# A change to a kernel

A Trainium2 kernel in raw Bass. Each change is traced through the code before it is run; then its result is given, and at the end why.

## The inputs

The reference program's inputs, by name, type and shape:

~~~text
L0_attn_x: float32 [2, 1024, 128]
L0_attn_norm_w: float32 [128]
L0_attn_Wq: float32 [128, 128]
L0_attn_Wk: float32 [128, 128]
L0_attn_Wv: float32 [128, 128]
L0_attn_Wqf: float32 [8, 16]
L0_attn_Wkf: float32 [8, 16]
L0_attn_Wout: float32 [256, 128]
L0_ffn_Wgate: float32 [128, 8]
L0_ffn_bgate: float32 [8]
L0_ffn_W1: float32 [8, 128, 256]
L0_ffn_b1: float32 [8, 256]
L0_ffn_W2: float32 [8, 128, 256]
L0_ffn_b2: float32 [8, 256]
L0_ffn_Wg: float32 [8, 256, 256]
L0_ffn_bg: float32 [8, 256]
L0_ffn_Wl: float32 [8, 256, 256]
L0_ffn_bl: float32 [8, 256]
L0_ffn_W3: float32 [8, 256, 128]
L0_ffn_b3: float32 [8, 128]
~~~

## The kernel

This version passes the check below. Parts that the changes do not touch are left out, as marked.

~~~python
from contextlib import ExitStack
import numpy as np
import concourse.bass as bass
from concourse import mybir
ALU = mybir.AluOpType
ACT = mybir.ActivationFunctionType
AX = mybir.AxisListType
F32 = mybir.dt.float32
BF16 = mybir.dt.bfloat16
B, T, D = 2, 1024, 128
H, HD = 16, 8
WINDOW = 64
CH = 128
NC = B * T // CH
GC = 4
NG = NC // GC
GT = GC * CH
UNITS = 4
UD = HD + 1
NF = UD * (UD + 1) // 2
FS = 48
SLOTW = 288
PR = 2 * FS
# ... lines 24 to 30 left out
E, F = 8, 256
TOPK = 2
N = B * T
REGION = N + CH
ROW = D + 2 * E
NT = TOPK * N // CH + E - 1
MORE = NT - E
# ... lines 38 to 87 left out
def build(nc, ins, con, out):
    with ExitStack() as ctx:
        sb = lambda n, s, d=F32: ctx.enter_context(nc.sbuf_tensor(n, s, d))
        sem = lambda n: ctx.enter_context(nc.semaphore(n))
# ... lines 92 to 96 left out
        ident = sb("ident", [128, 128])
# ... lines 98 to 120 left out
        hT = sb("hT", [D, WINDOW + N])
        kv_tok = sb("kv_tok", [CH, NC, 3, D])
        rest = sb("rest", [D, 3, GT])
        w12_ = sb("w12", [D, E * 2 * F])
        wgl_ = sb("wgl", [128, E * 2 * 2 * F])
# ... lines 126 to 133 left out
        phik = sb("phik", [CH, 2, H, FS])
        v1 = sb("v1", [CH, 2, 2, 2, SLOTW])
# ... lines 136 to 153 left out
        bgate = sb("bgate", [128, E])
        iota8 = sb("iota8", [128, E])
        tokid = sb("tokid", [CH, NC])
        before = sb("before", [128, 128], BF16)
# ... lines 158 to 178 left out
        table = sb("table", [1, 2, MORE], mybir.dt.int32)
        counts_i = sb("counts_i", [1, E], mybir.dt.int32)
        ntile_i = sb("ntile_i", [1, E], mybir.dt.int32)
        ntile = sb("ntile", [1, E])
        ends = sb("ends", [1, E])
        tmpt = sb("tmpt", [1, 4, MORE])
        cmp8 = sb("cmp8", [1, 2, MORE, E])
# ... lines 186 to 206 stand in the diff
        res = [ks_[:].rearrange("p a w h t -> p (a w h t)").bitcast(F32)[:, 2048 * k:2048 * (k + 1)].rearrange("p (c d) -> p c d", c=NC) for k in range(2)]
        ps = ctx.enter_context(nc.psum_tensor("ps", [128, 8, 512], F32))
        SQ, ST, A, OUT0, OUT1, PHI, KV, TR = range(8)
        i_in, n_in, w_in, f_in, c_in, r_in, s_in = (sem(n) for n in ("i_in", "n_in", "w_in", "f_in", "c_in", "r_in", "s_in"))
        x_in = [sem(f"x_in{g}") for g in range(NG)]
        zeroed = sem("zeroed")
        wstep, wstep_c = sem("wstep"), sem("wstep_c")
        mv_ready, ve_ready, pow_ready, rb_ready, h_ready = (sem(n) for n in ("mv_ready", "ve_ready", "pow_ready", "rb_ready", "h_ready"))
        hps_ready, hT_ready = sem("hps_ready"), sem("hT_ready")
        proj_ready, part0, rest1, part1, part2 = (sem(n) for n in ("proj_ready", "part0", "rest1", "part1", "part2"))
        kv_proj, kv_even, kv_odd = sem("kv_proj"), sem("kv_even"), sem("kv_odd")
        parts_out = [sem(f"parts_out{g}") for g in range(NG)]
        keys0_in, keys1_in, win_in, lin_in = ([sem(f"{n}{p}") for p in range(2)] for n in ("keys0_in", "keys1_in", "win_in", "lin_in"))
        sq_ready, max_done, nh_done, mneg_ready = sem("sq_ready"), sem("max_done"), sem("nh_done"), sem("mneg_ready")
        a_ready, square_done, amask_ready = sem("a_ready"), sem("square_done"), sem("amask_ready")
        phi_ready, phisq_done, inter_done = sem("phi_ready"), sem("phisq_done"), sem("inter_done")
        us, ut_done, v1_ready, phik_ready, cross_ready, kv_ready, state_done, state_zeroed = (sem(n) for n in ("us", "ut_done", "v1_ready", "phik_ready", "cross_ready", "kv_ready", "state_done", "state_zeroed"))
        st_ready, exp_done, out_ready, evac_done = sem("st_ready"), sem("exp_done"), sem("out_ready"), sem("evac_done")
        t_out, t_cat, cat_copied, wout_ready = (sem(n) for n in ("t_out", "t_cat", "cat_copied", "wout_ready"))
        den_ready, rec_ready, att_ready = (sem(n) for n in ("den_ready", "rec_ready", "att_ready"))
        xaffine, xh_ready, x1_ready, st2_done, mv2_ready, ve2_ready, rstd2_ready, h2_ready = (
            sem(n) for n in ("xaffine", "xh_ready", "x1_ready", "st2_done", "mv2_ready", "ve2_ready", "rstd2_ready", "h2_ready"))
        done = sem("done")
        settled = sem("settled")
        xin_ready = [sem(f"xin_ready{k}") for k in range(4)]
        y_out = [sem(f"y_out{k}") for k in range(4)]
        (r_logit, r_top, r_idx, r_idxf, r_oh, r_member, r_gap, r_egap, r_ws, r_w, r_w2, r_tmp, r_row, r_place, r_placed, r_slotf, r_slot,
         r_count, pos_ready, staged, scattered) = tuple(sem(n) for n in (
# ... lines 235 to 248 stand in the diff
        def values16(tile, lo, hi):
# ... lines 250 to 262 stand in the diff
                    return t
                if t not in known:
                    if t == E:
                        engine.wait_ge(table_ready, 1)
# ... lines 267 to 280 stand in the diff
        def part_of(g, t, part):
            if t == 1:
                return kp[:, part, bass.ds(g * GT + WINDOW, GT)]
            return qa[:, t // 2, part, bass.ds(g * GT, GT)]
        def pad_regions(engine):
            engine.wait_ge(tail_ready, 1)
            for e in range(E):
                row = engine.value_load(tail_i[0:1, e:e + 1], min_val=0, max_val=E * REGION - CH)
                engine.dma_start(routed[bass.ds(row, CH), :], padrows[:]).then_inc(padded, 16)
        block = ctx.enter_context(nc.Block())
        @block.sync
        def _(sp):
# ... lines 293 to 303 left out
            def router_in():
# ... lines 305 to 307 left out
                sp.dma_start(wout[:, 0, :], ins["Wout"][0:D, :]).then_inc(r_in, 16)
                sp.dma_start(wout[:, 1, :], ins["Wout"][D:2 * D, :]).then_inc(r_in, 16)
                sp.dma_start(wgate[:], ins["Wgate"]).then_inc(r_in, 16)
                sp.dma_start(bgate[:], ins["bgate"].rearrange("(a e) -> a e", a=1).to_broadcast([128, E])).then_inc(r_in, 16)
            def write_parts(g):
                sp.wait_ge(part2, 3 * (g + 1))
                for p in range(3):
                    sp.dma_start(qa_parts[p, :, :, :, g * GT:(g + 1) * GT].rearrange("d a h t -> h d a t"),
                                 qa[:, :, p, g * GT:(g + 1) * GT]).then_inc(parts_out[g], 16)
                    lo = WINDOW + g * GT if g else 0
                    sp.dma_start(k_parts[2 - p, :, :, lo:WINDOW + (g + 1) * GT].rearrange("d h t -> h d t"),
                                 kp[:, p, lo:WINDOW + (g + 1) * GT]).then_inc(parts_out[g], 16)
# ... lines 320 to 323 left out
            def load_keys(c, p, w, landed):
                for s, qp, kpp, n in RUNS:
                    lo = c * CH + w * WINDOW
                    sp.dma_start(ks[HD * s:HD * (s + n), p, w],
                                 k_parts[kpp:kpp + n, :, :, lo:lo + CH].rearrange("s d h t -> (s d) h t")).then_inc(landed, 16)
# ... lines 329 to 351 left out
            sp.wait_ge(r_in, 16 * N_R)
            sp.dma_start(routed[0:E * REGION, :].rearrange("(e r) w -> r e w", e=E)[0:CH],
                         padrows[:].rearrange("p (a w) -> p a w", a=1).to_broadcast([CH, E, ROW])).then_inc(first_padded, 16)
            for g in range(1, NG):
                sp.wait_ge(parts_out[g], 16 * WRITES)
# ... lines 357 to 386 stand in the diff
            sp.wait_ge(table_ready, 1)
            sp.wait_ge(padded, 16 * (E + 1))
            for j in range(E, NT):
                load_tile(j, j % 4)
            for k in range(4):
                sp.wait_ge(y_out[k], 16 * ((NT - k + 3) // 4))
            for g in range(NG):
                for k in range(2):
                    lo = k * N + g * GT
                    sp.dma_start(res[k][:, g * GC:(g + 1) * GC], results[lo:lo + GT, :].rearrange("(c p) d -> p c d", p=CH)).then_inc(res_in[g], 16)
# ... lines 397 to 401 left out
        def _(pe):
            mm = nc.tensor.matmul
            def weights_folded():
                pe.wait_ge(f_in, 16 * N_F)
                mm(ps[:, KV, 0:D], wfeat[:, 0, :], wfeat[:, 1, :], start=True, stop=True).then_inc(wstep, 1)
                pe.wait_ge(wstep_c, 1)
                mm(ps[:, PHI, 0:D], wqT[:], mblk[:], start=True, stop=True).then_inc(wstep, 1)
# ... lines 409 to 415 left out
            def group(g, last):
                pe.wait_ge(hT_ready, g + 1)
                if not g:
                    pe.wait_ge(w_in, 16 * N_W)
                for t, w in enumerate((wq[:], wkv[:, 0, :], wa[:])):
# ... lines 421 to 425 left out
                    mm(ps[:, SQ + t, :], w, hT[:, bass.ds(g * GT + WINDOW, GT)], start=True, stop=True).then_inc(proj_ready, 1)
                if not last:
                    transposes(g + 1)
                for cc in range(GC):
                    bank, lo = OUT0 + cc % 2, g * GT + cc * CH
# ... lines 431 to 443 left out
            pe.wait_ge(c_in, 16 * N_C)
            def positions(r):
                pe.wait_ge(r_member, r + 1)
                mm(ps[:, TR, 384:384 + E], before[:], member[:], start=True, stop=True)
                mm(ps[:, TR, 392:392 + E], ones[:], member[:], start=True, stop=True).then_inc(pos_ready, 1)
            def post(c, u, p):
                has = [0 <= c - k < NC for k in range(4)]
                if c == 1 and u == 0:
                    pe.wait_ge(r_in, 16 * N_R)
# ... lines 453 to 493 left out
            def window_scores(n, u, p, i):
# ... lines 495 to 499 left out
                j, hf = u // 2, u % 2
# ... lines 501 to 506 left out
            def linear_scores(n, u, p):
                if u == 0:
                    pe.wait_ge(lin_in[p], QUARTER * (n // (2 * UNITS) + 1))
                    pe.wait_ge(keys1_in[p], QUARTER * (n // (2 * UNITS) + 1))
                if not isinstance(n, int) or n:
                    pe.wait_ge(square_done, n)
                for g in range(4):
                    t = mm(ps[:, A, g * CH:(g + 1) * CH], ks[:, p, 1, 4 * u + g, :], as_[:, p, 4 * u + g, :], start=True, stop=True)
                t.then_inc(a_ready, 1)
                if u % 2 == 0:
                    if n:
                        pe.wait_ge(phisq_done, n // 2)
                    for r in range(2):
                        t = mm(ps[0:PR, PHI, :], sums[:, r, :], as_[:, p, 4 * (u + r):4 * (u + r) + 4, :], start=r == 0, stop=r == 1)
                    t.then_inc(phi_ready, 1)
            def chunk(c, p, i):
                later, kf = folded(c)
# ... lines 524 to 529 stand in the diff
                        window_scores(n + 1, 0, 1 - p, i + p)
                    if c and u:
                        post(c, u, p)
                    pe.wait_ge(mneg_ready, n + 1)
                    if n:
                        pe.wait_ge(exp_done, n)
                    for hh in range(8):
                        h = 8 * hf + hh
                        mm(ps[:, ST, hh * WINDOW:(hh + 1) * WINDOW], ks[:, p, j, h, :], qs[:, p, h, j * WINDOW:(j + 1) * WINDOW],
                           start=(hh == 0), stop=False, skip_group_check=True)
                    for pr in range(4):
                        for part in range(2):
                            t = mm(ps[:, ST, pr * CH:(pr + 1) * CH], mneg[:, u % 2, part, pr:pr + 1].to_broadcast([128, 128]), identb[:],
                                   start=False, stop=(part == 1), skip_group_check=True)
# ... lines 544 to 565 stand in the diff
                        if pair > 1:
                            pe.wait_ge(evac_done, pair - 1)
                        if c % (T // CH):
                            pe.wait_ge(state_done, 2 * folded(c - 1)[1] + j + 1)
                        elif c:
                            pe.wait_ge(state_zeroed, 1)
                        for g in range(4):
                            t = mm(ps[32 * g:32 * g + 32, bank, 0:CH], state[:, c % 2, j, 32 * g:32 * g + 32], phiq[:, pair % 2, g, :],
                                   start=True, stop=False, skip_group_check=True)
                        t.then_inc(inter_done, 1)
                    pe.wait_ge(amask_ready, n + 1)
# ... lines 577 to 582 stand in the diff
                        at = CH + hf * WINDOW
                        t = mm(ps[32 * g:32 * g + 32, bank, at:at + WINDOW], slot32(v1[:, p, j], 8 * hf + hh),
                               pmat[:, u % 2, hh, :], start=False, stop=True, skip_group_check=True)
                    t.then_inc(out_ready, 1)
            window_scores(0, 0, 0, 0)
            linear_scores(0, 0, 0)
            for c in range(NC):
                chunk(c, c % 2, c // 2)
            for c in range(NC, NC + 2):
                for u in range(UNITS):
# ... lines 593 to 645 stand in the diff
            act.dma_start(ident[:], con["ident"]).then_inc(i_in, 16)
            act.dma_start(norm_w[:], ins["norm_w"].rearrange("(d a) -> d a", a=1)).then_inc(n_in, 16)
            for dst, src in ((wq[:], ins["Wq"]), (wkv[:, 0, :], ins["Wk"]), (wkv[:, 1, :], ins["Wv"])):
                act.dma_start(dst, src).then_inc(w_in, 16)
            act.wait_ge(n_in, 16)
            def normed(g):
                act.wait_ge(hps_ready, g + 1)
                a_(hT[:, bass.ds(g * GT + WINDOW, GT)], ps[:, TR, :], ACT.Copy, scale=norm_w[:, 0:1]).then_inc(hT_ready, 1)
            def group(g, last):
                for t in range(3):
                    if not g and t == 2:
                        act.wait_ge(wstep, 2)
                        nc.scalar.mul(wa[:], ps[:, PHI, 0:D], 0.5).then_inc(wstep_c, 1)
                    act.wait_ge(proj_ready, 3 * g + t + 1)
                    a_(part_of(g, t, 0), ps[:, SQ + t, :], ACT.Copy, scale=float(HD) ** -0.5 if t == 0 else 1.0).then_inc(part0, 1)
                for t in range(3):
                    act.wait_ge(rest1, 3 * g + t + 1)
                    nc.scalar.copy(part_of(g, t, 1), rest[:, t, :]).then_inc(part1, 1)
                if not last:
                    normed(g + 1)
                for cc in range(0, GC, 2):
                    act.wait_ge(kv_proj, g * GC + cc + 1)
                    nc.scalar.copy(kv_tok[:, g * GC + cc].rearrange("p w d -> p (w d)"), ps[:, OUT0, 0:3 * D]).then_inc(kv_even, 1)
# ... lines 669 to 671 left out
            def gap_exp(r):
                act.wait_ge(r_gap, r + 1)
                a_(egap[:], gap[:], ACT.Exp).then_inc(r_egap, 1)
            def post(c, u):
# ... lines 676 to 678 left out
                if u == 0 and has[1]:
                    if c > 1:
                        act.wait_ge(x1_ready, c - 1)
                    a_(xh[:], x_all[:, c - 1, :], ACT.Identity, scale=xscale[:, c - 1:c], bias=xbias[:, c - 1:c]).then_inc(xh_ready, 1)
                if u == 1 and (has[1] or has[2]):
                    lo, hi = (0 if has[1] else 2), (3 if has[2] else 2)
                    act.wait_ge(t_cat, c)
                    nc.scalar.copy(catT[:, lo:hi].rearrange("p k t -> p (k t)"), ps[:, TR, lo * CH:hi * CH]).then_inc(cat_copied, 1)
                if u == 3 and has[2] and c >= NC:
                    gap_exp(c - 2)
            def squares(n, u):
# ... lines 690 to 692 left out
                a_(amat[:, u % 2].rearrange("p g t -> p (g t)"), ps[:, A, :], ACT.Square).then_inc(square_done, 1)
                if u % 2 == 0:
                    act.wait_ge(phi_ready, n // 2 + 1)
                    a_(phiq[:, n // 2 % 2].rearrange("p g t -> p (g t)"), ps[0:PR, PHI, :], ACT.Square).then_inc(phisq_done, 1)
            def chunk(c, p):
                for u in range(UNITS):
# ... lines 699 to 703 left out
                    a_(pmat[:, u % 2].rearrange("p g t -> p (g t)"), ps[:, ST, :], ACT.Exp).then_inc(exp_done, 1)
                    if c < NC - 1 or u < 3:
                        squares(n + 1, (u + 1) % 4)
                    if u % 2:
# ... lines 708 to 711 left out
                        nc.scalar.copy(linT[:, p, a, :], ps[:, bank, 0:CH])
                        nc.scalar.copy(winT[:, p, :, a * WINDOW:(a + 1) * WINDOW],
                                       ps[:, bank, CH:2 * CH].rearrange("p (k t) -> p k t", k=2)).then_inc(evac_done, 1)
            act.wait_ge(xaffine, 1)
            squares(0, 0)
            for c in range(NC):
                chunk(c, c % 2)
# ... lines 719 to 751 stand in the diff
            v = nc.vector
            v.memset(hT[:, 0:WINDOW], 0.0).then_inc(settled, 1)
            var = mv[:, :, 1]
            def statistics(g):
                at = slice(g * GC, (g + 1) * GC)
# ... lines 757 to 765 left out
                v.tensor_scalar(vareps[:, 1, at], var[:, at], 1.0 + EPS_RMS, EPS_RMS * EPS_LN, ALU.mult, ALU.add).then_inc(ve_ready, 1)
            def residual_affine():
                dve.wait_ge(pow_ready, NG + 1)
                v.scalar_tensor_tensor(out=xbias[:], in0=mv[:, :, 0], scalar=-1.0, in1=rstd[:], op0=ALU.mult, op1=ALU.mult)
                v.tensor_scalar(xscale[:], rstd[:], 1.0, None, ALU.add).then_inc(xaffine, 1)
            def weights_masked():
                dve.wait_ge(f_in, 16 * N_F)
                dve.wait_ge(wstep, 1)
                v.tensor_tensor(mblk[:], ps[:, KV, 0:D], blockdiag[:], ALU.mult).then_inc(wstep_c, 1)
            def key_features(c, p):
                later, kf = folded(c)
# ... lines 777 to 781 left out
                if later:
                    if kf:
                        dve.wait_ge(cross_ready, kf)
                        dve.wait_ge(phik_ready, kf)
# ... lines 786 to 789 left out
                t.then_inc(v1_ready, 1)
                if later:
                    dve.wait_ge(us, kf * 2 + 1)
                    v.tensor_reduce(usum[:], u_tok[:], AX.X, ALU.add).then_inc(us, 1)
                    dve.wait_ge(us, kf * 2 + 2)
                    v.scalar_tensor_tensor(out=ut[:], in0=u_tok[:], scalar=2.0, in1=usum[:].to_broadcast([CH, H, UD]),
                                           op0=ALU.mult, op1=ALU.subtract).then_inc(ut_done, 1)
                    dve.wait_ge(ut_done, kf + 1)
                    v.tensor_tensor(phik[:, p, :, 0:UD], ut[:], u_tok[:], ALU.mult).then_inc(phik_ready, 1)
            def rows(g):
# ... lines 800 to 802 left out
                for cc in range(GC):
                    at = g * GC + cc
                    t = v.tensor_scalar(h_tok[:, cc, :], x_all[:, at, :], mv[:, at, 0:1], rboth[:, at:at + 1], ALU.subtract, ALU.mult)
                t.then_inc(h_ready, 1)
            def group(g, last):
                if not last:
                    rows(g + 1)
                for t in range(3):
# ... lines 811 to 815 left out
                    v.scalar_tensor_tensor(out=rest[:, t, :], in0=ps[:, SQ + t, :], scalar=float(HD) ** -0.5 if t == 0 else 1.0,
                                           in1=part_of(g, t, 0), op0=ALU.mult, op1=ALU.subtract).then_inc(rest1, 1)
# ... lines 818 to 938 left out
            def maxima(n, b, between=None):
# ... lines 940 to 942 left out
                v.tensor_reduce(mrow[:], ps[:, SQ, :].rearrange("p (a k) -> p a k", k=CH), AX.X, ALU.max).then_inc(max_done, 1)
# ... lines 944 to 948 left out
                v.tensor_scalar(mneg[:, b, 0], mrow[:], -1.0, None, ALU.mult).then_inc(nh_done, 1)
                dve.wait_ge(nh_done, n + 1)
                v.scalar_tensor_tensor(out=mneg[:, b, 1], in0=mrow[:], scalar=-1.0, in1=mneg[:, b, 0],
                                       op0=ALU.mult, op1=ALU.subtract).then_inc(mneg_ready, 1)
            def chunk(c, p, i):
                later, kf = folded(c)
                for u in range(UNITS):
                    n = c * UNITS + u
                    def next_state():
# ... lines 958 to 960 left out
                        dve.wait_ge(kv_ready, UNITS * kf + u + 1)
# ... lines 962 to 964 left out
                        v.tensor_tensor(grf(state[:, (c + 1) % 2, a])[:, :, :, 0:UD], grf(ps[0:PR, KV, 8 * a * UD:8 * (a + 1) * UD]),
                                        grf(statemask[:]), ALU.mult).then_inc(state_done, 1)
# ... lines 967 to 984 left out
            v.scalar_tensor_tensor(out=tail_i[:], in0=region0[0:1, :], scalar=float(CH), in1=count[0:1, :],
                                   op0=ALU.add, op1=ALU.max).then_inc(tail_ready, 1)
# ... lines 987 to 991 left out
            link(v.tensor_tensor_scan(ends[:], ntile[:], ntile[:], 0.0, ALU.add, ALU.bypass))
# ... lines 993 to 996 left out
            link(v.tensor_reduce(tmpt[:, 1], cmp8[:, 0], AX.X, ALU.add))
            link(v.tensor_tensor(cmp8[:, 1], cmp8[:, 0], e3(ntile[:]), ALU.mult))
            link(v.tensor_reduce(tmpt[:, 2], cmp8[:, 1], AX.X, ALU.add))
            link(v.tensor_tensor(tmpt[:, 0], tmpt[:, 0], tmpt[:, 2], ALU.subtract))
            link(v.tensor_scalar(tmpt[:, 0], tmpt[:, 0], float(CH), float(CH), ALU.mult, ALU.add))
# ... lines 1002 to 1050 stand in the diff
                v.tensor_tensor(res[0][:, at], res[0][:, at], res[1][:, at], ALU.add).then_inc(res_sum, 1)
                dve.wait_ge(res_sum, g + 1)
                v.tensor_tensor(x_all[:, at], x_all[:, at], res[0][:, at], ALU.add).then_inc(out_sum, 1)
        @block.gpsimd
        def _(pool):
            q = nc.gpsimd
            q.memset(minus_half[:], -0.5).then_inc(zeroed, 1)
            q.memset(v1[:], 0.0).then_inc(zeroed, 1)
            q.memset(kp[:, :, 0:WINDOW], 0.0).then_inc(zeroed, 1)
            pool.wait_ge(zeroed, 3)
            q.memset(values16(v1[:].rearrange("p k w a x -> p (k w a) x"), HD, UD), 1.0).then_inc(zeroed, 1)
            for g in range(NG):
                at = slice(g * GC, (g + 1) * GC)
                pool.wait_ge(ve_ready, g + 1)
                q.tensor_tensor(rboth[:, at], vareps[:, 1, at], minus_half[:, at], ALU.pow).then_inc(pow_ready, 1)
                if g == 0:
                    q.memset(state[:], 0.0).then_inc(zeroed, 1)
                    q.memset(phik[:], 0.0).then_inc(zeroed, 1)
                    q.memset(u_tok[:, :, 0:1], 1.0).then_inc(zeroed, 1)
            for g in range(NG):
                for t in range(1, 3):
                    pool.wait_ge(part1, 3 * g + t + 1)
                    q.tensor_tensor(part_of(g, t, 2), rest[:, t, :], part_of(g, t, 1), ALU.subtract).then_inc(part2, 1)
                if g == 0:
                    q.tensor_scalar(vareps[:, 0, :], mv[:, :, 1], EPS_LN, None, ALU.add).then_inc(rb_ready, 1)
                    pool.wait_ge(rb_ready, 1)
                    q.tensor_tensor(rstd[:], vareps[:, 0, :], minus_half[:], ALU.pow).then_inc(pow_ready, 1)
            def cross_products(c, p, part):
                if part == 0:
                    pool.wait_ge(us, folded(c)[1] * 2 + 1)
                at = UD
# ... lines 1082 to 1086 left out
                if part:
                    t.then_inc(cross_ready, 1)
            def scatter(b, k):
                q.indirect_dma_start(routed, bass.IndirectOffsetOnAxis(slot[:, b, k:k + 1], 0), routed_row[:, b, :], None).then_inc(scattered[b], 16)
# ... lines 1091 to 1119 left out
            def chunk(c, p, i):
                for u in range(UNITS):
# ... lines 1122 to 1127 left out
                    if u == 0 and c == T // CH - 1:
# ... lines 1129 to 1132 left out
            cross_products(0, 0, 0)
            cross_products(0, 0, 1)
            for c in range(NC):
                chunk(c, c % 2, c // 2)
# ... lines 1137 to 1151 stand in the diff
    arrays = {k: np.ascontiguousarray(inputs[v]) for k, v in _NAMES.items()}
    arrays["WqT"] = np.ascontiguousarray(np.transpose(inputs["L0_attn_Wq"]))
# ... lines 1154 to 1159 stand in the diff
    for group, aps, pre in ((arrays, ins, "in_"), (con, cin, "const_")):
        for k, a in group.items():
            feed[pre + k] = a
            aps[k] = nc.dram_tensor(pre + k, a.shape, mybir.dt.from_np(a.dtype), kind="ExternalInput").ap()
    out = nc.dram_tensor("out", (B, T, D), F32, kind="ExternalOutput").ap()
    build(nc, ins, cin, out)
    r = _run(nc, [feed], core_ids=[0])
    return r.results[0]["out"]
~~~

## The check

Each version is built for the chip and then run in the instruction-level simulator with its race detector on. The run must end, and the outputs must be finite and agree with the reference within bounds. A version can fail by a data race, a semaphore race, a deadlock, NaN or inf, wrong values, a read of memory that it has not written, or a refusal by the build. The simulator fills memory that was never written with NaN and refuses most reads of bytes that still belong to an earlier tile.

## Change 1, to the kernel above

~~~diff
--- before.py
+++ after.py
@@ -186,21 +186,18 @@
         tail_i = sb("tail_i", [1, E], mybir.dt.int32)
         w12 = w12_[:].rearrange("p (e f) -> p e f", e=E)
         wgl = wgl_[:].rearrange("p (e k f) -> p e k f", e=E, k=2)
-        b12 = sb("b12", [128, E, 2 * F])
         b3 = sb("b3", [128, E, D])
+        w3 = sb("w3", [128, E, 2, D])
+        biasT = sb("biasT", [128, E, 8])
+        bcol = sb("bcol", [128, 4, 8])
         late0 = kv_tok[:].rearrange("p c w d -> p (c w d)")
-        bgl = late0[:, 0:E * 2 * F].rearrange("p (e f) -> p e f", e=E)
-        w3 = late0[:, E * 2 * F:E * 2 * F + E * 2 * D].rearrange("p (e k d) -> p e k d", e=E, k=2)
-        x12, glb = (hT[:, o:o + 1024].rearrange("p (a f) -> p a f", a=2) for o in (0, 1024))
+        wb12 = late0[:, 0:8 * F].rearrange("p (a f) -> p a f", a=4)
+        wbgl = late0[:, 8 * F:16 * F].rearrange("p (a k f) -> p a k f", a=2, k=2)
         late2 = qas_[:].rearrange("p a w h t -> p (a w h t)").bitcast(F32)
-        z = late2[:, 0:512].rearrange("p (a f) -> p a f", a=2)
-        og = late2[:, 512:1024].rearrange("p (a f) -> p a f", a=2)
-        oT = late2[:, 1024:1536].rearrange("p (a k t) -> p a k t", a=2, k=2)
-        sg = late2[:, 1536:2048].rearrange("p (a f) -> p a f", a=2)
-        yw = late2[:, 2048:2560].rearrange("p (a d) -> p a d", a=4)
-        late3 = rest[:].rearrange("p c t -> p (c t)")
-        zxT = late3[:, 0:768].rearrange("p (a k t) -> p a k t", a=2, k=3)
-        yb = late3[:, 768:1024].rearrange("p (a d) -> p a d", a=2)
+        xT = late2[:, 0:256].rearrange("p (a t) -> p a t", a=2)
+        x2, z, sg, o = (late2[:, b:b + 512].rearrange("p (a h t) -> p a h t", a=2, h=2) for b in (512, 1024, 1536, 2048))
+        yw = late2[:, 2560:3072].rearrange("p (a d) -> p a d", a=4)
+        yb = late2[:, 3072:3328].rearrange("p (a d) -> p a d", a=2)
         xin = sb("xin", [CH, 4, ROW])
         mweight = sb("mweight", [CH, 4])
         mrowid = sb("mrowid", [CH, 4], mybir.dt.uint32)
@@ -235,14 +232,15 @@
              "r_logit", "r_top", "r_idx", "r_idxf", "r_oh", "r_member", "r_gap", "r_egap", "r_ws", "r_w", "r_w2", "r_tmp", "r_row", "r_place",
              "r_placed", "r_slotf", "r_slot", "r_count", "pos_ready", "staged")) + ([sem("scattered0"), sem("scattered1")],)
         tab, tail_ready, table_ready, padded, first_padded = sem("tab"), sem("tail_ready"), sem("table_ready"), sem("padded"), sem("first_padded")
-        e_in, b_in = sem("e_in"), sem("b_in")
-        (tzx_ready, zx_copied, x12_ready, x12_added, z_ready, meta_copied, gl_ready, gl_added, silu_done, o_ready, to_ready,
-         oT_copied, y_ready, y_added, y_weighted) = (sem(n) for n in (
-             "tzx_ready", "zx_copied", "x12_ready", "x12_added", "z_ready", "meta_copied", "gl_ready", "gl_added",
-             "silu_done", "o_ready", "to_ready", "oT_copied", "y_ready", "y_added", "y_weighted"))
+        e_in = sem("e_in")
+        wb12_in, wbgl_ready = [sem(f"wb12_in{k}") for k in range(4)], sem("wbgl_ready")
+        (tx_ready, xT_copied, bcol_ready, x2_ready, x1w_ready, x2_added, z_ready, meta_copied, g_ready, l_ready, silu_done, o_ready,
+         y_ready, y_added, y_weighted) = (sem(n) for n in (
+             "tx_ready", "xT_copied", "bcol_ready", "x2_ready", "x1w_ready", "x2_added", "z_ready", "meta_copied", "g_ready", "l_ready",
+             "silu_done", "o_ready", "y_ready", "y_added", "y_weighted"))
         res_in = [sem(f"res_in{g}") for g in range(NG)]
         res_sum, out_sum = sem("res_sum"), sem("out_sum")
-        TZX, X12, Y, TO, GL = SQ, ST, A, PHI, OUT0
+        TX, X2, X1, G, L, Y = SQ, ST, A, OUT0, OUT1, PHI
         def slot32(tile, h):
             lo = 128 * (h // 4 % 2) + 32 * (h % 4)
             return tile[:, h // 8, lo:lo + 32]
@@ -250,13 +248,6 @@
             return tile.rearrange("p a (r x) -> p a r x", r=2)[:, :, :, 0:128].rearrange("p a r (g f) -> p a r g f", f=32)[:, :, :, :, lo:hi]
         def folded(c):
             return c % (T // CH) != T // CH - 1, c - c // (T // CH)
-        def settle(engine):
-            engine.wait_ge(settled, 1)
-        def computed(engine, value):
-            if not isinstance(value, int):
-                value = engine.snap(engine.to_reg(value))
-            settle(engine)
-            return value
         def run_steps(engine, step, places=()):
             def expert_of(t):
                 if t < E:
@@ -267,14 +258,14 @@
                     known[t] = engine.value_load(table[0:1, 0, t - E:t - E + 1], min_val=0, max_val=E - 1)
                 return known[t]
             known = {}
-            for j in range(-2, NT + 2):
+            for j in range(-2, NT + 1):
                 for d in places:
                     if 0 <= j + d < NT:
                         expert_of(j + d)
                 step(j, j % 4, lambda d: (j + d) // 4, lambda d: expert_of(j + d))
                 known.pop(j - 3, None)
         x_dram = ins["x"].rearrange("b (c p) d -> p (b c) d", p=CH)
-        N_W, N_F, N_C, N_R = 3, 4, 4, 12
+        N_W, N_F, N_C, N_R, N_E = 3, 4, 4, 12, 10
         WRITES = 6
         QUARTER = 16 * len(RUNS)
         split = lambda n: ins[n].rearrange("(a e) f -> a e f", a=1).to_broadcast([128, E, ins[n].shape[1]])
@@ -357,30 +348,33 @@
             pieces = [(w12[:, :, 0:F], ins["W1"].rearrange("e d f -> d e f"), e_in), (w12[:, :, F:], ins["W2"].rearrange("e d f -> d e f"), e_in)] + [
                 (wgl[:, :, k, lo:lo + F], ins[n][:, k * 128:(k + 1) * 128, :].rearrange("e d f -> d e f"), e_in)
                 for k in range(2) for lo, n in ((0, "Wg"), (F, "Wl"))] + [
-                (b12[:, :, 0:F], split("b1"), b_in), (b12[:, :, F:], split("b2"), b_in), (b3[:], split("b3"), b_in)]
+                (w3[:, :, k, :], ins["W3"][:, k * 128:(k + 1) * 128, :].rearrange("e d f -> d e f"), e_in) for k in range(2)] + [
+                (b3[:], split("b3"), e_in), (biasT[:], ins["biasT"].rearrange("p (e c) -> p e c", e=E), e_in)]
             for c in range(2, NC):
                 load_stack(c)
                 for dst, src, got in pieces[c - 3:c - 2] if c >= 3 else ():
                     sp.dma_start(dst, src).then_inc(got, 16)
-            sp.wait_ge(v1_ready, NC)
-            sp.dma_start(bgl[:, :, 0:F], split("bg")).then_inc(b_in, 16)
-            sp.dma_start(bgl[:, :, F:], split("bl")).then_inc(b_in, 16)
-            for k in range(2):
-                sp.dma_start(w3[:, :, k, :], ins["W3"][:, k * 128:(k + 1) * 128, :].rearrange("e d f -> d e f")).then_inc(b_in, 16)
             sp.dma_start(routed[E * REGION:E * REGION + CH, :], padrows[:]).then_inc(padded, 16)
             for p in range(2):
                 sp.wait_ge(scattered[p], 16 * NC)
             def load_tile(j, k):
                 if j >= 4:
-                    sp.wait_ge(tzx_ready, j - 1)
+                    sp.wait_ge(tx_ready, j - 3)
                     sp.wait_ge(meta_copied, j - 3)
                 if j < E:
                     row = j * REGION
                 else:
                     row = sp.value_load(table[0:1, 1, j - E:j - E + 1], min_val=0, max_val=E * REGION)
                 sp.dma_start(xin[:, k, :], routed[bass.ds(row, CH), :]).then_inc(xin_ready[k], 16)
+                if j >= E:
+                    if j >= E + 4:
+                        sp.wait_ge(x1w_ready, j - 3)
+                    e = sp.value_load(table[0:1, 0, j - E:j - E + 1], min_val=0, max_val=E - 1)
+                    sp.dma_start(wb12[:, k, :], w12[:, bass.ds(e, 1), :].rearrange("p a f -> p (a f)")).then_inc(wb12_in[k], 16)
             for j in range(4):
                 load_tile(j, j)
+            sp.wait_ge(e_in, 16 * N_E)
+            sp.wait_ge(v1_ready, NC)
             pad_regions(sp)
             for j in range(4, E):
                 load_tile(j, j % 4)
@@ -524,6 +518,18 @@
                 for u in range(UNITS):
                     n = c * UNITS + u
                     j, hf, pair = u // 2, u % 2, n // 2
+                    pe.wait_ge(v1_ready, c + 1)
+                    if later:
+                        pe.wait_ge(phik_ready, kf + 1)
+                        pe.wait_ge(cross_ready, kf + 1)
+                        if u % 2 == 0 and (kf or u):
+                            pe.wait_ge(state_done, 2 * kf + j)
+                        for g in range(2 * hf, 2 * hf + 2):
+                            at = 4 * j + g
+                            t = mm(ps[0:PR, KV, 2 * at * UD:2 * (at + 1) * UD], phik[:, p, 2 * at:2 * at + 2, :].rearrange("p h f -> p (h f)"),
+                                   v1[:, p, 1, j, :].rearrange("p (r x) -> p r x", r=2)[:, :, 32 * g:32 * g + UD],
+                                   start=c % (T // CH) == 0 and at == 0, stop=True, skip_group_check=True)
+                        t.then_inc(kv_ready, 1)
                     if u < 3:
                         window_scores(n + 1, u + 1, p, i)
                     elif c < NC - 1:
@@ -544,22 +550,6 @@
                     t.then_inc(st_ready, 1)
                     if c and u == 0:
                         post(c, u, p)
-                    if u < 3:
-                        linear_scores(n + 1, u + 1, p)
-                    elif c < NC - 1:
-                        linear_scores(n + 1, 0, 1 - p)
-                    pe.wait_ge(v1_ready, c + 1)
-                    if later:
-                        pe.wait_ge(phik_ready, kf + 1)
-                        pe.wait_ge(cross_ready, kf + 1)
-                        if u % 2 == 0 and (kf or u):
-                            pe.wait_ge(state_done, 2 * kf + j)
-                        for g in range(2 * hf, 2 * hf + 2):
-                            at = 4 * j + g
-                            t = mm(ps[0:PR, KV, 2 * at * UD:2 * (at + 1) * UD], phik[:, p, 2 * at:2 * at + 2, :].rearrange("p h f -> p (h f)"),
-                                   v1[:, p, 1, j, :].rearrange("p (r x) -> p r x", r=2)[:, :, 32 * g:32 * g + UD],
-                                   start=c % (T // CH) == 0 and at == 0, stop=True, skip_group_check=True)
-                        t.then_inc(kv_ready, 1)
                     bank = OUT0 + pair % 2
                     if u % 2 == 0:
                         pe.wait_ge(phisq_done, pair + 1)
@@ -577,6 +567,10 @@
                     for g in range(4):
                         mm(ps[32 * g:32 * g + 32, bank, 0:CH], slot32(v1[:, p, 1], 4 * u + g), amat[:, u % 2, g, :],
                            start=False, stop=True, skip_group_check=True)
+                    if u < 3:
+                        linear_scores(n + 1, u + 1, p)
+                    elif c < NC - 1:
+                        linear_scores(n + 1, 0, 1 - p)
                     pe.wait_ge(exp_done, n + 1)
                     for hh in range(8):
                         g, r = hh % 4, hh // 4
@@ -593,53 +587,59 @@
                     post(c, u, c % 2)
             pe.wait_ge(x1_ready, NC)
             pe.wait_ge(r_count, NC)
-            pe.wait_ge(e_in, 16 * 6)
-            pe.wait_ge(b_in, 16 * 7)
-            def rhs(ap):
+            pe.wait_ge(e_in, 16 * N_E)
+            def flat(ap):
                 return ap.rearrange("p a f -> p (a f)")
             def step(j, k, turn, expert):
-                static = isinstance(j, int)
-                on = lambda d: not static or 0 <= j + d < NT
-                if (on(0) or on(2)) and not (static and j == -2):
-                    pe.wait_ge(zx_copied, j + 2)
-                if on(0):
-                    pe.wait_ge(z_ready, j + 1)
-                    for s in range(2):
-                        t = nc.tensor.transpose(ps[:, TZX, s * CH:(s + 1) * CH], z[:, k % 2, s * CH:(s + 1) * CH], ident[:])
+                on = lambda d: 0 <= j + d < NT
+                half = lambda h: slice(h * 128, (h + 1) * 128)
+                if on(1):
+                    q = (k + 1) % 2
+                    w = w12[:, j + 1, :] if j + 1 < E else wb12[:, (k + 1) % 4, :]
+                    if j + 1 >= E:
+                        pe.wait_ge(wb12_in[(k + 1) % 4], 16 * ((j + 1 - E) // 4 + 1))
+                    pe.wait_ge(xT_copied, j + 2)
+                    if j >= 0:
+                        pe.wait_ge(z_ready, 2 * (j + 1))
+                    for h in range(2):
+                        t = mm(ps[:, X2, half(h)], w[:, F + h * 128:F + (h + 1) * 128], xT[:, q, :], start=True, stop=True)
+                    t.then_inc(x2_ready, 1)
+                    for h in range(2):
+                        t = mm(ps[:, X1, half(h)], w[:, half(h)], xT[:, q, :], start=True, stop=True)
+                    t.then_inc(x1w_ready, 1)
+                if on(-1):
+                    e, q = expert(-1), (k + 1) % 2
+                    pe.wait_ge(o_ready, 2 * j)
+                    if j > 1:
+                        pe.wait_ge(y_added, j - 1)
+                    for h in range(2):
+                        t = mm(ps[:, Y, 0:D], o[:, q, h, :], flat(w3[:, bass.ds(e, 1), h, :]), start=(h == 0), stop=(h == 1))
+                    t.then_inc(y_ready, 1)
                 if on(2):
                     pe.wait_ge(xin_ready[(k + 2) % 4], 16 * (turn(2) + 1))
-                    t = nc.tensor.transpose(ps[:, TZX, 2 * CH:3 * CH], xin[:, (k + 2) % 4, 0:D], ident[:])
-                if on(0) or on(2):
-                    t.then_inc(tzx_ready, 1)
-                if on(1):
-                    pe.wait_ge(zx_copied, computed(pe, j + 2))
-                    if not static or j >= 0:
-                        pe.wait_ge(x12_added, computed(pe, j + 1))
-                    mm(ps[:, X12, :], zxT[:, (k + 1) % 2, 2, :], rhs(w12[:, bass.ds(expert(1), 1), :]), start=True, stop=True).then_inc(x12_ready, 1)
-                if on(-2):
-                    pe.wait_ge(oT_copied, computed(pe, j - 1))
-                    if not static or j > 2:
-                        pe.wait_ge(y_added, computed(pe, j - 2))
-                    e = expert(-2)
-                    for s in range(2):
-                        t = mm(ps[:, Y, 0:D], oT[:, k % 2, s, :], rhs(w3[:, bass.ds(e, 1), s, :]), start=(s == 0), stop=(s == 1))
-                    t.then_inc(y_ready, 1)
+                    if j > -2:
+                        pe.wait_ge(xT_copied, j + 2)
+                    nc.tensor.transpose(ps[:, TX, 0:CH], xin[:, (k + 2) % 4, 0:D], ident[:]).then_inc(tx_ready, 1)
                 if on(0):
-                    pe.wait_ge(zx_copied, computed(pe, j + 3))
-                    if not static or j > 0:
-                        pe.wait_ge(gl_added, computed(pe, j))
-                    e = expert(0)
-                    for s in range(2):
-                        t = mm(ps[:, GL, :], zxT[:, k % 2, s, :], rhs(wgl[:, bass.ds(e, 1), s, :]), start=(s == 0), stop=(s == 1))
-                    t.then_inc(gl_ready, 1)
-                if on(-1):
-                    pe.wait_ge(o_ready, j)
-                    if not static or j > 1:
-                        pe.wait_ge(oT_copied, j - 1)
-                    for s in range(2):
-                        t = nc.tensor.transpose(ps[:, TO, s * CH:(s + 1) * CH], og[:, (k + 1) % 2, s * CH:(s + 1) * CH], ident[:])
-                    t.then_inc(to_ready, 1)
-            run_steps(pe, step, (-2, 0, 1))
+                    q = k % 2
+                    w = wgl[:, j] if j < E else wbgl[:, q]
+                    if j >= E:
+                        pe.wait_ge(wbgl_ready, j - E + 1)
+                    pe.wait_ge(z_ready, 2 * (j + 1))
+                    if j:
+                        pe.wait_ge(silu_done, 2 * j)
+                    for h in range(2):
+                        for r in range(2):
+                            t = mm(ps[:, G, half(h)], w[:, r, half(h)], z[:, q, r, :], start=(r == 0), stop=(r == 1))
+                        t.then_inc(g_ready, 1)
+                    if j:
+                        pe.wait_ge(o_ready, 2 * j)
+                    for h in range(2):
+                        for r in range(2):
+                            t = mm(ps[:, L, half(h)], w[:, r, F + h * 128:F + (h + 1) * 128], z[:, q, r, :],
+                                   start=(r == 0), stop=(r == 1))
+                        t.then_inc(l_ready, 1)
+            run_steps(pe, step, (0,))
         @block.scalar
         def _(act):
             a_ = nc.scalar.activation
@@ -719,33 +719,34 @@
             for c in range(NC, NC + 2):
                 for u in range(UNITS):
                     post(c, u)
+            act.wait_ge(e_in, 16 * N_E)
             def step(j, k, turn, expert):
-                static = isinstance(j, int)
-                on = lambda d: not static or 0 <= j + d < NT
-                if on(-2):
-                    act.wait_ge(to_ready, j - 1)
-                    if not static or j > 3:
-                        act.wait_ge(y_ready, j - 3)
-                    nc.scalar.copy(oT[:, k % 2].rearrange("p a t -> p (a t)"), ps[:, TO, 0:F]).then_inc(oT_copied, 1)
-                if on(0) or on(2):
-                    act.wait_ge(tzx_ready, j + 3)
-                    if not static or j > -1:
-                        act.wait_ge(x12_ready, j + 1)
-                    if not static or j > 1:
-                        act.wait_ge(gl_ready, j - 1)
-                    lo, hi = (0 if on(0) else 2), (3 if on(2) else 2)
-                    nc.scalar.copy(zxT[:, k % 2, lo:hi, :].rearrange("p k t -> p (k t)"), ps[:, TZX, lo * CH:hi * CH]).then_inc(zx_copied, 1)
+                on = lambda d: 0 <= j + d < NT
+                half = lambda h: slice(h * 128, (h + 1) * 128)
+                if on(1):
+                    m, q = (k + 1) % 4, (k + 1) % 2
+                    act.wait_ge(bcol_ready, j + 2)
+                    act.wait_ge(x2_ready, j + 2)
+                    for h in range(2):
+                        a_(x2[:, q, h, :], ps[:, X2, half(h)], ACT.Identity, bias=bcol[:, m, h:h + 1]).then_inc(x2_added, 1)
+                if on(2):
+                    act.wait_ge(tx_ready, j + 3)
+                    if j >= 0:
+                        act.wait_ge(x1w_ready, j + 1)
+                    nc.scalar.copy(xT[:, k % 2, :], ps[:, TX, 0:CH]).then_inc(xT_copied, 1)
                 if on(-1):
-                    act.wait_ge(gl_added, j)
-                    if not static or j > 2:
-                        act.wait_ge(o_ready, j - 2)
-                    a_(sg[:, (k + 1) % 2, :], glb[:, (k + 1) % 2, 0:F], ACT.Silu).then_inc(silu_done, 1)
-                if on(-2):
-                    act.wait_ge(y_added, j - 1)
-                    act.wait_ge(meta_copied, j - 1)
-                    if not static or j >= 6:
-                        act.wait_ge(y_out[(k + 2) % 4], 16 * turn(-2))
-                    a_(yw[:, (k + 2) % 4, :], yb[:, k % 2, :], ACT.Copy, scale=mweight[:, (k + 2) % 4:(k + 2) % 4 + 1]).then_inc(y_weighted, 1)
+                    m = (k + 3) % 4
+                    act.wait_ge(y_added, j)
+                    act.wait_ge(meta_copied, j)
+                    if j >= 5:
+                        act.wait_ge(y_out[m], 16 * turn(-1))
+                    a_(yw[:, m, :], yb[:, (k + 1) % 2, :], ACT.Copy, scale=mweight[:, m:m + 1]).then_inc(y_weighted, 1)
+                if on(0):
+                    if j > 1:
+                        act.wait_ge(o_ready, 2 * (j - 1))
+                    for h in range(2):
+                        act.wait_ge(g_ready, 2 * j + h + 1)
+                        a_(sg[:, k % 2, h, :], ps[:, G, half(h)], ACT.Silu, bias=bcol[:, k, 4 + h:5 + h]).then_inc(silu_done, 1)
             run_steps(act, step)
         @block.vector
         def _(dve):
@@ -1002,49 +1003,50 @@
             link(v.scalar_tensor_tensor(out=tmpt[:, 3], in0=tmpt[:, 1], scalar=float(REGION), in1=tmpt[:, 0], op0=ALU.mult, op1=ALU.add))
             link(v.tensor_scalar(table[:, 0, :], tmpt[:, 1], float(E - 1), None, ALU.min))
             v.tensor_scalar(table[:, 1, :], tmpt[:, 3], float(E * REGION), None, ALU.min).then_inc(table_ready, 1)
-            dve.wait_ge(b_in, 16 * 7)
+            dve.wait_ge(e_in, 16 * N_E)
             def flat(ap):
                 return ap.rearrange("p a f -> p (a f)")
             def step(j, k, turn, expert):
-                static = isinstance(j, int)
-                on = lambda d: not static or 0 <= j + d < NT
+                on = lambda d: 0 <= j + d < NT
+                half = lambda h: slice(h * 128, (h + 1) * 128)
                 if on(-1):
-                    dve.wait_ge(gl_ready, computed(dve, j))
-                    e = expert(-1)
+                    m, q = (k + 3) % 4, (k + 1) % 2
+                    if j > 2:
+                        dve.wait_ge(y_ready, j - 2)
+                    for h in range(2):
+                        dve.wait_ge(silu_done, 2 * (j - 1) + h + 1)
+                        dve.wait_ge(l_ready, 2 * (j - 1) + h + 1)
+                        v.scalar_tensor_tensor(out=o[:, q, h, :], in0=ps[:, L, half(h)], scalar=bcol[:, m, 6 + h:7 + h], in1=sg[:, q, h, :],
+                                               op0=ALU.add, op1=ALU.mult).then_inc(o_ready, 1)
+                if on(1):
+                    m, q = (k + 1) % 4, (k + 1) % 2
+                    dve.wait_ge(bcol_ready, j + 2)
+                    dve.wait_ge(x1w_ready, j + 2)
+                    if j > 0:
+                        dve.wait_ge(l_ready, 2 * j)
+                    for h in range(2):
+                        dve.wait_ge(x2_added, 2 * (j + 1) + h + 1)
+                        v.scalar_tensor_tensor(out=z[:, q, h, :], in0=ps[:, X1, half(h)], scalar=bcol[:, m, 2 + h:3 + h], in1=x2[:, q, h, :],
+                                               op0=ALU.add, op1=ALU.mult).then_inc(z_ready, 1)
+                if on(-1):
                     q = (k + 1) % 2
-                    if not static or j > 2:
-                        dve.wait_ge(silu_done, j - 2)
-                        dve.wait_ge(o_ready, j - 2)
-                    v.tensor_tensor(glb[:, q, :], ps[:, GL, :], flat(bgl[:, bass.ds(e, 1), :]), ALU.add).then_inc(gl_added, 1)
-                    dve.wait_ge(silu_done, j)
-                    dve.wait_ge(gl_added, j)
-                    if not static or j > 2:
-                        dve.wait_ge(to_ready, j - 2)
-                    v.tensor_tensor(og[:, q, :], sg[:, q, :], glb[:, q, F:], ALU.mult).then_inc(o_ready, 1)
+                    dve.wait_ge(y_ready, j)
+                    if j > 2:
+                        dve.wait_ge(y_weighted, j - 2)
+                    v.tensor_tensor(yb[:, q, :], ps[:, Y, 0:D], flat(b3[:, bass.ds(expert(-1), 1), :]), ALU.add).then_inc(y_added, 1)
                 if on(1):
-                    dve.wait_ge(x12_ready, computed(dve, j + 2))
-                    q = (k + 1) % 2
-                    e = expert(1)
-                    if not static or j > 0:
-                        dve.wait_ge(z_ready, j)
-                    v.tensor_tensor(x12[:, q, :], ps[:, X12, :], flat(b12[:, bass.ds(e, 1), :]), ALU.add).then_inc(x12_added, 1)
-                if on(-2):
-                    dve.wait_ge(y_ready, computed(dve, j - 1))
-                    if not static or j > 3:
-                        dve.wait_ge(y_weighted, computed(dve, j - 3))
-                    v.tensor_tensor(yb[:, k % 2, :], ps[:, Y, 0:D], flat(b3[:, bass.ds(expert(-2), 1), :]), ALU.add).then_inc(y_added, 1)
-                if on(1):
-                    dve.wait_ge(x12_added, j + 2)
-                    if not static or j > 0:
-                        dve.wait_ge(tzx_ready, j + 2)
-                    v.tensor_tensor(z[:, q, :], x12[:, q, 0:F], x12[:, q, F:], ALU.mult).then_inc(z_ready, 1)
-                    m = (k + 1) % 4
-                    if not static or j >= 3:
+                    m, e = (k + 1) % 4, expert(1)
+                    dve.wait_ge(tx_ready, j + 2)
+                    if j >= 3:
                         dve.wait_ge(y_weighted, j - 2)
                         dve.wait_ge(y_out[m], 16 * turn(1))
                     v.tensor_copy(mweight[:, m:m + 1], xin[:, m, bass.ds(e + D, 1)])
                     v.tensor_copy(mrowid[:, m:m + 1], xin[:, m, bass.ds(e + (D + E), 1)]).then_inc(meta_copied, 1)
-            run_steps(dve, step, (-2, -1, 1))
+                if on(2):
+                    if j >= 2:
+                        dve.wait_ge(silu_done, 2 * (j - 1))
+                    v.tensor_copy(bcol[:, (k + 2) % 4, :], flat(biasT[:, bass.ds(expert(2), 1), :])).then_inc(bcol_ready, 1)
+            run_steps(dve, step, (2,))
             for g in range(NG):
                 at = slice(g * GC, (g + 1) * GC)
                 dve.wait_ge(res_in[g], 32)
@@ -1137,15 +1139,22 @@
             for c in range(NC, NC + 2):
                 for u in range(UNITS):
                     post(c, u, c % 2, c // 2)
+            pool.wait_ge(e_in, 16 * N_E)
+            pool.wait_ge(v1_ready, NC)
             def step(j, k, turn, expert):
-                if not isinstance(j, int) or 0 <= j - 2 < NT:
-                    m = (k + 2) % 4
-                    pool.wait_ge(y_weighted, computed(pool, j - 1))
+                if E <= j + 1 < NT:
+                    if j + 1 >= E + 2:
+                        pool.wait_ge(l_ready, 2 * j)
+                    q.tensor_copy(wbgl[:, (k + 1) % 2].rearrange("p k f -> p (k f)"),
+                                  wgl[:, bass.ds(expert(1), 1)].rearrange("p a k f -> p (a k f)")).then_inc(wbgl_ready, 1)
+                if 0 <= j - 1 < NT:
+                    m = (k + 3) % 4
+                    pool.wait_ge(y_weighted, j)
                     q.indirect_dma_start(results, bass.IndirectOffsetOnAxis(mrowid[:, m:m + 1], 0), yw[:, m, :], None,
                                          bounds_check=RESULTS - 1, oob_is_err=False).then_inc(y_out[m], 16)
-            run_steps(pool, step)
+            run_steps(pool, step, (1,))
 _NAMES = {"x": "L0_attn_x", "norm_w": "L0_attn_norm_w", "Wq": "L0_attn_Wq", "Wk": "L0_attn_Wk", "Wv": "L0_attn_Wv", "Wout": "L0_attn_Wout",
-          **{n: "L0_ffn_" + n for n in ("Wgate", "bgate", "W1", "b1", "W2", "b2", "Wg", "bg", "Wl", "bl", "W3", "b3")}}
+          **{n: "L0_ffn_" + n for n in ("Wgate", "bgate", "W1", "W2", "Wg", "Wl", "W3", "b3")}}
 def kernel(**inputs):
     import concourse.bacc as _bacc
     from concourse.bass_utils import run_bass_kernel_spmd as _run
@@ -1154,6 +1163,8 @@
     arrays["WqfT"] = np.ascontiguousarray(np.tile(np.transpose(inputs["L0_attn_Wqf"]), (1, H)))
     arrays["WkfT"] = np.ascontiguousarray(np.tile(np.transpose(inputs["L0_attn_Wkf"]), (1, H)))
     arrays["Wout"] = np.ascontiguousarray(arrays["Wout"].reshape(2, 2, 2, 4, HD, D).transpose(0, 1, 3, 2, 4, 5).reshape(2 * D, D))
+    biases = np.stack([inputs["L0_ffn_" + n].reshape(E, 2, 128) for n in ("b2", "b1", "bg", "bl")], 1)
+    arrays["biasT"] = np.ascontiguousarray(np.transpose(biases, (3, 0, 1, 2)).reshape(128, E * 8))
     con = constants()
     nc = _bacc.Bacc("TRN2", target_bir_lowering=False, num_devices=1)
     feed, ins, cin = {}, {}, {}
~~~

### Trace

1. The hunks, in order.
- Buffers: `b12` leaves; `w3`, `biasT`, `bcol` get own space; `wb12`, `wbgl` alias `kv_tok`; `xT, x2, z, sg, o, yw, yb` alias `qas_`.
- Semaphores: `b_in` and the transpose-back set leave; `wb12_in[4]`, `wbgl_ready`, `g_ready`, `l_ready`, `x1w_ready` and others arrive. Banks become TX=SQ, X2=ST, X1=A, G=OUT0, L=OUT1, Y=PHI.
- `settle` and `computed` go; `run_steps` ends at NT; N_E=10.
- SP: ten pieces on `e_in`, late loads dropped, `load_tile` also fetches `wb12`.
- PE attention: KV products move to the top of a step, `linear_scores(n+1)` behind the A products.
- PE, ACT, DVE and Pool expert steps are rewritten feature-major; host code adds `biasT`.

2. Space and shapes. `b12` frees 8·512·4 = 16384 bytes per partition; `w3` 8192, `biasT` 256 and `bcol` 128 take 8576. `kv_tok` holds 16·3·128 = 6144 floats; the aliases end at 4096. `late2` ends at 3328; the declaration of `qas_` is left out, so its size is not checked directly. Semaphores grow by four. No fault shows.

3. Weights and biases. `pieces` has 2+4+2+2 = 10 entries, issued for c=3..12, and every user waits `e_in` for 160. The host stacks b2, b1, bg, bl, giving columns 0:2, 2:4, 4:6, 6:8. Uses are `h` for X2, `2+h` for X1, `4+h` for Silu and `6+h` for L. They match.

4. Attention reorder. Could KV at the step's top deadlock? It waits `v1_ready` c+1, `phik_ready` and `cross_ready` kf+1 before `window_scores(n+1)`. Pool visibly runs `cross_products(0,0,...)` before its chunks, but the place of `key_features(c+1)` in the DVE chunk is left out. At u=2, `state_done` 2kf+1 comes from DVE's state update after `kv_ready` of u=1, which PE has already given. The printed lines show no cycle. `linear_scores(n+1)` needs `square_done` n+1, and ACT gives the squares of step n before needing `a_ready` n+2; that closes.

That KV wait is informative: at u=2 it awaits the read of a=0 columns although u=2 writes other columns of KV. It keeps a bank, and not just bytes, apart.

5. Expert loop front. NT=39, j runs -2..39. At j=-2 PE transposes tile 0, ACT copies it (`tx_ready` 1), DVE fills `bcol` slot 0. At j=-1 PE multiplies tile 0 into X2 and X1 after `xT_copied` 1. Middle, j=19: tile 20 is in slot 0; `wb12_in[0]` must be 16·((20-8)//4+1) = 64, and tiles 8, 12, 16, 20 have each added 16. `z_ready` 40 shows tile 19 has left X1, and through `x2_added` X2. The transpose of tile 21 awaits `xT_copied` 21, so tile 20 is out of TX. At j=39 only tile 38's Y work remains for PE: `o_ready` 78 equals 2·39.

6. Slot reuse.
- `xT` tile j+2 awaits `x1w_ready` j+1, the end of tile j.
- `z` tile j+1 awaits `l_ready` 2j, the last read of tile j-1.
- `sg` tile j awaits `o_ready` 2(j-1); `o` tile j-1 awaits `y_ready` j-2.
- `bcol` tile j+2 awaits `silu_done` 2(j-1), covering ACT's reads of tile j-2; DVE's own reads of that tile's other columns are covered by its wait for `y_ready` j, which PE raises after `o_ready` 2j.
- `wb12` reload awaits `x1w_ready` j-3, tile j-4; `wbgl` tile j+1 awaits `l_ready` 2j.
- `yb` awaits `y_weighted` j-2, and `yw` awaits `y_out` turn(-1).
All are tight but sufficient.

7. Dynamic expert values. PE loads at place 0 and uses -1; DVE loads at 2 and uses 2, 1 and -1; Pool loads and uses 1. `known.pop(j - 3, None)` removes later than the last use. The first dynamic tile, 8, waits `table_ready`; SP waits for it explicitly. Pool's new copy is SBUF to SBUF, so the rule that bars GpSimd from PSUM does not touch it. Its region was `kv_tok`, released by `v1_ready` NC.

8. Cycle check for j=10. PE tile 11 needs z of tile 10, made in DVE step 9 from PE's step-9 products and ACT's step-9 `x2`. PE's Y of tile 9 needs `o` of tile 9 in DVE step 10, before DVE waits tile 11. `o` needs the Silu of tile 9 from ACT step 9. PE's G needs `wbgl` tile 10, copied in Pool step 9 after `l_ready` 18, given in PE step 8. No cycle.

9. Bank G. PE writes in one bank:
`t = mm(ps[:, G, half(h)], ...)`, then per half `t.then_inc(g_ready, 1)`.
Half 0 is columns 0..127 and half 1 columns 128..255, both in 2 KiB bank OUT0, all 128 partitions. ACT does `act.wait_ge(g_ready, 2 * j + h + 1)` and `a_(sg[:, k % 2, h, :], ps[:, G, half(h)], ACT.Silu, ...)`.
For j=0: `g_ready`=1 after half 0 releases ACT's read of G columns 0..127. PE meanwhile goes straight on to `mm(ps[:, G, half(1)], ...)` with no wait between. Is anything ordering that write against the read? `silu_done, 2 * j` is awaited only before half 0 of the tile, and for the previous tile. Nothing orders them.
The bytes differ, but the Trainium skill's PSUM page states that two engines in one bank and quadrant collide even on disjoint columns, with an error and wrong data, and that PSUM must be guarded by bank.

10. Bank L repeats it. `l_ready` is raised per half; DVE waits `l_ready` 2(j-1)+h+1 and reads `ps[:, L, half(0)]` while PE may write `half(1)` of OUT1. DVE also needs `silu_done` of that half, which only delays it and orders nothing against PE's second half. X2, X1, Y and TX are free of this: each increments once after all its matmuls, and the next write awaits the readers.

11. Start flags. In G, half 1's `start` clears bits of the bank after half 0's two matmuls have ended, so the sums stay right; no value fault follows.

12. Weighing. Counts, slots, weights and biases hold, and no cycle is visible; the hidden DVE order in step 4 is an unseen deadlock risk. The unordered pair in G, met at tile 0, and the same in L, exists on every schedule as a missing order between a TensorE write and an ACT or DVE read of one bank. The forecast is a PSUM bank conflict reported as a data race; the doubt is whether disjoint columns are counted by the detector.

Verdict before the run: it fails with a data race (chance of passing: 31 in 100).

### Result

The version failed with a data race.

~~~text
PsumBankConflict: PSUM bank conflict (core 0): Activation READ(ps) and the earlier PE WRITE(ps) both use PSUM bank 3, partitions 0-31, and nothing orders them: the earlier instruction is PE instruction #3133 and engine Activation is only synchronized with PE instructions through #3131.
Prior Instruction I-5636 :  PE Matmult out=[dt.float32@ps_set+1664:[[4096, 128], [1, 128]]] in=[dt.float32@qas_set+1152:[[4096, 128], [1, 128]], dt.float32@wgl_set+640:[[8192, 128], [1, 128]]] start_tensor_calc=False stop_tensor_calc=True tile_size=(128, 128) tile_position=(0, 0)  update:S[g_ready]++1
Current Instruction I-7961 : ACT Activation wait:S[g_ready]>=1 out=[dt.float32@qas_set+1536:[[4096, 128], [1, 128]]] in=[dt.float32@ps_set+1536:[[4096, 128], [1, 128]], dt.float32@bcol_set+4:[[32, 128], [1, 1]], 1, 0] func=ActivationFunctionType.Silu  update:S[silu_done]++1
~~~

## Trying a fix

Step 9 found this: PE #3133, writing ps+1664, is the second product of half 1 of tile 0; ACT reads ps+1536, half 0 of bank 3, after g_ready>=1, ordered only through #3131. Both G consumers need the whole tile; step 10's L wait needs the same.

~~~diff
--- before.py
+++ after.py
@@ -746,5 +746,5 @@
                         act.wait_ge(o_ready, 2 * (j - 1))
                     for h in range(2):
-                        act.wait_ge(g_ready, 2 * j + h + 1)
+                        act.wait_ge(g_ready, 2 * j + 2)
                         a_(sg[:, k % 2, h, :], ps[:, G, half(h)], ACT.Silu, bias=bcol[:, k, 4 + h:5 + h]).then_inc(silu_done, 1)
             run_steps(act, step)
@@ -1016,5 +1016,5 @@
                     for h in range(2):
                         dve.wait_ge(silu_done, 2 * (j - 1) + h + 1)
-                        dve.wait_ge(l_ready, 2 * (j - 1) + h + 1)
+                        dve.wait_ge(l_ready, 2 * j)
                         v.scalar_tensor_tensor(out=o[:, q, h, :], in0=ps[:, L, half(h)], scalar=bcol[:, m, 6 + h:7 + h], in1=sg[:, q, h, :],
                                                op0=ALU.add, op1=ALU.mult).then_inc(o_ready, 1)
~~~

Each first read of G or L now follows all four products of its tile, while silu_done 2j and o_ready 2j already hold the next writes behind both reads. PE needs neither consumer between the halves, so no cycle arises. Counts and space stay unchanged. X2, X1, TX and Y already signal whole tiles. The remaining risk is a fault later in the dynamic tiles, the wb12 and wbgl copies or the left-out lines, hidden by the stop at tile 0. Chance of passing: 85 in 100.

The patched version passed the check.

The run confirms that waiting for both halves orders the reported pair, and it met no later fault (not run on a chip). The patch cures the fault. It gives up the overlap of the first half's Silu, or of DVE's first read of L, with PE's second half. Halves in separate banks would keep it: the printed bank line gives KV and TR no expert role. The L hunk was not tested alone.

## Why change 1 failed

The Trainium skill's PSUM page decides: two engines may not touch one bank and quadrant at once, disjoint columns included. In the kernel before, `gl_ready` rose once, after both matmuls, and the next write waited for `gl_added`. A chip would be harmed when the accesses overlap: that page measures error 1004 and wrong reads (this kernel not run on a chip).

The trace in hindsight. Step 9 decided it, and its reasoning holds. Step 10's second fault in L was not run to; the patched version orders it by `l_ready, 2 * j`. The result settles step 12's doubt: disjoint columns of one bank do count for the detector. The row step of 4096 for `qas_set` in the message also settles step 2's open size, as the aliases end at 3328. Step 4 rested partly on left-out DVE lines, and step 7's release of `kv_tok` by `v1_ready` on partly left-out readers; the patched version's run met no deadlock or race there.

To carry over. When one increment per tile is split into one per half so that a reader starts early, check that the halves lie in different PSUM banks or in different 32-partition quadrants, because a matmul into other columns of the bank and quadrant being read can still collide with that read.
